# A change to a kernel

A Trainium2 kernel in raw Bass. Each change is traced through the code before it is run; then its result is given, and at the end why.

## The kernel

This version passes the check below. Parts that the changes do not touch are left out, as marked.

~~~python
from contextlib import ExitStack
import numpy as np
import concourse.bass as bass
from concourse import mybir
ALU = mybir.AluOpType
ACT = mybir.ActivationFunctionType
AX = mybir.AxisListType
F32 = mybir.dt.float32
F32R = mybir.dt.float32r
BF16 = mybir.dt.bfloat16
I32 = mybir.dt.int32
U32 = mybir.dt.uint32
B, S, D = 4, 512, 512
H, NOPE, ROPE, VD, LORA = 16, 128, 64, 128, 128
E, SH, F = 16, 2, 256
P = 128
DC = D // P
FC = F // P
TB = S // P
NT = B * TB
# ... lines 21 to 27 left out
NBLK = (B * S * TOP - E) // PB + E
NE = E + SH
VECS = 6
class Chain:
    def __init__(self, eng, sem, base=0):
        self.eng, self.sem, self.base, self.n = eng, sem, base, 0
    def after(self, ins):
        ins.then_inc(self.sem, 1)
        self.wait()
    def wait(self):
        self.n += 1
        self.eng.wait_ge(self.sem, self.base + self.n)
class Kernel:
    def __init__(self, nc, ctx, ins, out):
        self.nc, self.ctx, self.out = nc, ctx, out
        self.ins = ins
        self.sems = []
        d = lambda name, shape, dt: nc.dram_tensor(name, shape, dt, kind="Internal").ap()
        self.mod_d = d("mod_d", [B, VECS * D], F32)
        self.wqk_d = d("wqk_d", [H, P, 2, DC, P], F32)
        self.hT_d = d("hT_d", [B, P, DC, 2, S], F32)
        self.cT_d = d("cT_d", [B, P, 2, S], F32)
        self.kpe_d = d("kpe_d", [B, P, 2, S], F32)
        self.c_d = d("c_d", [B, P, TB, 2, P], F32)
        self.qpe_d = d("qpe_d", [B, H * HALF // P, P, P // HALF, S], F32)
# ... lines 53 to 57 left out
        self.h2_d = d("h2_d", [B * S, D], F32)
        self.h2T_d = d("h2T_d", [P, DC, 2, S], F32)
        self.y_d = d("y_d", [NBLK * PB, D], F32)
        self.ident = self.sb("ident", [P, P], F32)
    def sb(self, name, shape, dt, ctx=None):
        return (ctx or self.ctx).enter_context(self.nc.sbuf_tensor(name, shape, dt))
    def ps(self, name, shape, dt, ctx):
        return ctx.enter_context(self.nc.psum_tensor(name, shape, dt))
    def sem(self, name):
        self.sems.append(self.nc.alloc_semaphore(name=name))
        return self.sems[-1]
# ... lines 69 to 73 left out
def split3(nc, out, pairs):
    last = None
    for n, (sh, sl, mh, ml) in enumerate(pairs):
        nc.tensor.matmul(out, sh, mh, start=n == 0, stop=False)
        nc.tensor.matmul(out, sh, ml, start=False, stop=False)
        last = nc.tensor.matmul(out, sl, mh, start=False, stop=n == len(pairs) - 1)
    return last
class Front:
    def __init__(self, K, ctx):
        sb = lambda n, s, d: K.sb(n, s, d, ctx)
        self.x0 = sb("f_x0", [P, TB, D], F32)
        self.mask = sb("f_mask", [P, S], BF16)
        self.st = sb("f_st", [P, TB, 6], F32)
        self.mv = sb("f_mv", [P, TB, 2], F32)
# ... lines 88 to 93 stand in the diff
    def stats(self, nc, dve, b, x, seen):
        ch = Chain(dve, self.dch, b * (2 * TB))
# ... lines 96 to 106 left out
    def norm(self, nc, dve, b, x):
        dve.wait_ge(self.rstd_ok, b + 1)
        for t in range(TB):
            m = nc.vector.tensor_scalar(x[:, t], x[:, t], self.mv[:, t, 0:1], self.rs[:, t:t + 1], ALU.subtract, ALU.mult)
# ... lines 111 to 114 left out
class Batch:
    def __init__(self, K, ctx, hT):
        self.hT = hT
        self.cT = K.sb("a_cT", [P, 2, 2, S], F32R, ctx)
        self.kpe = K.sb("a_kpe", [P, 2, 2, S], F32R, ctx)
        self.cv = K.sb("a_cv", [P, TB, 2, P], F32R, ctx)
        self.wqk = K.sb("a_wqk", [P, 2, 2, DC, P], F32R, ctx)
        self.qpe = K.sb("a_qpe", [P, 2, S], F32R, ctx)
# ... lines 123 to 128 left out
        self.K = K
# ... lines 130 to 135 left out
    def raw(self, sp, b, e, q, shared):
        g_, w_, d_ = ("sg", "sw1", "sw2") if shared else ("rg", "rw1", "rw2")
        one = bass.ds(e, 1)
        row = slice(q * P, (q + 1) * P)
        f_, o = slice(q // 2 * P, (q // 2 + 1) * P), q % 2 * (D // 2)
        ins = self.K.ins
        for n, src in enumerate((ins["L0_ffn_" + g_][one, row, :], ins["L0_ffn_" + w_][one, row, :],
                                 ins["L0_ffn_" + d_][one, f_, o:o + D // 2])):
            sp.dma_start(self.rw[:, b, n * F:(n + 1) * F], src.rearrange("a p f -> (a p) f")).then_inc(self.raw_in[b], 16)
    def stored(self, eng):
        for u in range(2):
            eng.wait_ge(self.out_h[u], 16 * (B // 2 + 1 - u))
            eng.wait_ge(self.out_q[u], 16 * (B * TB // 2 + 1))
            eng.wait_ge(self.out_s[u], 32 * (H // 2))
        eng.wait_ge(self.out_k, 16 * (P // HALF + 1) * B)
        eng.wait_ge(self.out_c, 16 * B)
class Weights:
    def __init__(self, K, ctx):
        sb = lambda n, s, d: K.sb(n, s, d, ctx)
        self.spare = sb("w_spare", [P, DC, 2, S], F32)
# ... lines 156 to 160 left out
        self.wqT = sb("w_wqT", [P, D], F32)
        self.kvT = sb("w_kvT", [P, KVD], F32)
# ... lines 163 to 169 stand in the diff
    NC = LORA + ROPE
    GH = P // HALF
    NG = H // GH
    KST = 16 * (GH + 1)
    FEW = B - 1
    assert NG == TB == DC == 4 and ROPE + ROPE == P and 1 + FEW * (NG + 1) == H
# ... lines 176 to 182 stand in the diff
        wpe = sb("p_wpe", [P, DC, 2, NG, 2, P], F32R)
        wc = sb("p_wc", [P, DC, 2, 2 * P], F32R)
        mc = sb("p_mc", [P, 2, 2, DC], F32)
        hT = [sb("p_hT", [P, DC, 2, S], F32R), A.hT[:, 0]]
        ck_ = sb("p_ck", [P, 2, 2, S], F32R)
        cr_ = sb("p_cr", [P, TB, 2, P], F32R)
        qs = sb("p_qs", [P, 2, 4, S], F32R)
        xs = [X.x0, N.x]
# ... lines 191 to 198 left out
        ck = lambda b, n: A.cT[:, 0] if b == FEW and n == 0 else ck_[:, n]
        cr = lambda b: cr_ if b < FEW else A.cv
        wcst = N.h[:, :, :].rearrange("p a n -> p (a n)")[:, 0:DC * NC].rearrange("p (c n) -> p c n", c=DC)
        wst = qs[:, :, :, :].bitcast(F32).rearrange("p a b n -> p (a b n)").rearrange("p (c n) -> p c n", c=DC)
        px = K.ps("p_px", [P, 2, S], F32, ctx)
        pc = K.ps("p_pc", [P, 2, S], F32, ctx)
        pq = K.ps("p_pq", [P, 2, 2, S], F32, ctx)
        pw, pm = pq[:, 1, 0], pq[:, 1, 1]
        pr = pc[0:B, 1]
        w_in, wc_in, t_in, w_hi, w_lo = (K.sem("p_w_in"), K.sem("p_wc_in"), X.t_in, K.sem("p_w_hi"), K.sem("p_w_lo"))
        x_n, x_t, mc_ok = X.x_n, K.sem("p_x_t"), K.sem("p_mc_ok")
# ... lines 210 to 214 left out
        out_h, out_q, out_k, out_c = A.out_h, A.out_q, A.out_k, A.out_c
        const_in, c_in, silu, cs_t, cs_ok = (K.sem("w_const_in"), K.sem("w_c_in"), K.sem("w_silu"), K.sem("w_cs_t"),
                                             K.sem("w_cs_ok"))
        wm_in = [K.sem("w_wm_in0"), K.sem("w_wm_in1")]
        row_mm, row_ok, col_t, col_ok = K.sem("w_row_mm"), K.sem("w_row_ok"), K.sem("w_col_t"), K.sem("w_col_ok")
        mask_in, mask_z, k_in = K.sem("w_mask_in"), K.sem("w_mask_z"), K.sem("p_k_in")
        mod_mm, mod_ev, mod_ok, dch = K.sem("w_mod_mm"), K.sem("w_mod_ev"), K.sem("w_mod_ok"), K.sem("w_dch")
        mod_out = [K.sem("w_mod_out0"), K.sem("w_mod_out1")]
        in_s, out_s = [K.sem("w_in0"), K.sem("w_in1")], A.out_s
        tr, ev, mm, s_hi, s_lo = K.sem("w_tr"), K.sem("w_ev"), K.sem("w_mm"), K.sem("w_hi"), K.sem("w_lo")
        def store_q(sp, b, g):
# ... lines 226 to 232 stand in the diff
                u = h % 2
                sp.dma_start(W.wq[:, u], K.ins["L0_attn_wq"].rearrange("(c p) n -> p c n", p=P)[
                    :, :, h * QD:h * QD + NOPE]).then_inc(in_s[u], 16)
                sp.dma_start(W.wkv[:, u], K.ins["L0_attn_wkv_b"][:, h * KVD:(h + 1) * KVD]).then_inc(in_s[u], 16)
                sp.dma_start(W.wo[:, u], K.ins["L0_attn_wo"][h * VD:(h + 1) * VD, :]).then_inc(in_s[u], 16)
            def load_mod(v):
                sp.dma_start(W.wm[:, v % 2], K.ins["L0_wmod"].rearrange("(c p) (v n) -> v p c n", p=P, n=D)[v]
                             ).then_inc(wm_in[v % 2], 16)
            def head(h):
# ... lines 242 to 246 left out
                sp.dma_start(K.wqk_d[h:h + 1].rearrange("a p s c n -> p (a s) (c n)"),
                             W.hl[:, u].bitcast(F32)).then_inc(out_s[u], 16)
                sp.dma_start(K.mhl_d[h // 2, :, u], W.ml[:, u].bitcast(F32)).then_inc(out_s[u], 16)
# ... lines 250 to 266 left out
            def store_mod(v):
                sp.wait_ge(mod_ok, v - 1)
                sp.dma_start(K.mod_d[:, v * D:(v + 1) * D], W.mrow[:, v % 2]).then_inc(mod_out[v % 2], 16)
            sp.dma_start(K.ident[:, :], K.ins["c_const"][0]).then_inc(const_in, 16)
            sp.dma_start(cs, K.ins["L0_c"]).then_inc(c_in, 16)
            load_x(0)
            load_mod(0)
            sp.dma_start(wcst[:, :, :], K.ins["L0_attn_wkv_a"].rearrange("(c p) n -> p c n", p=P)).then_inc(wc_in, 16)
            load_mod(1)
            load(0)
            wqv = K.ins["L0_attn_wq"].rearrange("(c p) (h q) -> p c h q", p=P, q=QD)
            for c in range(DC):
                sp.dma_start(wst[:, c].rearrange("p (h q) -> p h q", q=ROPE), wqv[:, c, :, NOPE:QD]).then_inc(w_in, 16)
            sp.dma_start(maskf, K.ins["c_const"][1]).then_inc(mask_in, 16)
            load_x(1)
            load(1)
            sp.dma_start(N.rows[:, :, :], K.ins["c_rope"].rearrange("a p n -> p a n")).then_inc(t_in, 16)
            sp.wait_ge(row_mm, 2)
            load_mod(2)
            load_mod(3)
            head(0)
            for b in range(FEW):
# ... lines 289 to 295 left out
                for g in range(NG):
# ... lines 297 to 299 left out
                        store_k(b)
                    elif g == 2:
# ... lines 302 to 312 stand in the diff
                sp.wait_ge(out_s[u], 32 * (H // 2))
                sp.wait_ge(mod_out[u], 16 * (len(MODS) // 2))
            for i in range(2):
# ... lines 316 to 321 stand in the diff
            store_q(sp, b, 0)
            sp.wait_ge(out_q[0], 16 * (b * NG // 2 + 2))
            for i in range(2):
                A.load_q(sp, i, i)
# ... lines 326 to 329 left out
        def gpsimd(pool):
# ... lines 331 to 338 left out
            nc.gpsimd.memset(X.half[:, :], -0.5).then_inc(X.pch, 1)
            pool.wait_ge(X.pch, 1)
            X.rstd(nc, pool, 0)
            nc.gpsimd.memset(X.mask[:, 0:S - P], 0.0).then_inc(mask_z, 1)
            pool.wait_ge(mask_in, 16)
            nc.gpsimd.tensor_copy(X.mask[:, S - P:S], maskf).then_inc(mask_z, 1)
            X.rstd(nc, pool, 1)
            for b in range(B):
                for g in range(NG):
                    add(b, g)
                    if g == NG - 1 and b + 2 < B:
                        X.rstd(nc, pool, b + 2)
                    q_low(b, g)
            pool.wait_ge(q_lo, B * NG)
        def scalar(act):
# ... lines 354 to 365 left out
            def take(h):
                act.wait_ge(tr, h + 1)
                nc.scalar.activation(W.wqT[:, :], pw, ACT.Copy).then_inc(ev, 1)
                nc.scalar.activation(W.kvT[:, :], pm[:, 0:KVD], ACT.Copy).then_inc(ev, 1)
            def high(h):
# ... lines 371 to 374 left out
                nc.scalar.activation(W.hl[:, u, 0], pw, ACT.Copy).then_inc(s_hi, 1)
                nc.scalar.activation(W.ml[:, u, 0], pm, ACT.Copy).then_inc(s_hi, 1)
# ... lines 377 to 439 left out
        def vector(dve):
            ch = Chain(dve, dch)
            def columns(b):
                nc.vector.tensor_copy(mc[:, b % 2], modcol[:, batch(b)]).then_inc(mc_ok, 1)
            def stats(b):
                X.stats(nc, dve, b, xs[b % 2], (b % 2, b // 2 * 16 + 16))
            def norm(b):
                X.norm(nc, dve, b, xs[b % 2])
                columns(b)
            def h_whole_low(b, c):
                v = b % 2
                dve.wait_ge(h_hi, b * DC + c + 1)
                nc.vector.tensor_scalar(hf[:, c % 2], px[:, c % 2], mc[:, v, 1, c:c + 1], mc[:, v, 0, c:c + 1],
                                        ALU.mult, ALU.add).then_inc(h_full, 1)
                dve.wait_ge(h_full, b * DC + c + 1)
                nc.vector.tensor_tensor(hT[v][:, c, 1], hf[:, c % 2], hT[v][:, c, 0].bitcast(F32), ALU.subtract).then_inc(h_lo, 1)
            def low(h):
                u = h % 2
                dve.wait_ge(s_hi, 2 * h + 1)
                nc.vector.tensor_tensor(W.hl[:, u, 1], pw, W.hl[:, u, 0].bitcast(F32), ALU.subtract).then_inc(s_lo, 1)
                dve.wait_ge(s_hi, 2 * h + 2)
                nc.vector.tensor_tensor(W.ml[:, u, 1], pm, W.ml[:, u, 0].bitcast(F32), ALU.subtract).then_inc(s_lo, 1)
# ... lines 462 to 475 stand in the diff
                    ch.after(nc.vector.tensor_scalar(m, m, 0.25, None, ALU.max))
                    ch.after(nc.vector.tensor_tensor(m, m, W.msgn[:, :], ALU.mult))
                dve.sem_inc(mod_ok, 1)
# ... lines 479 to 481 left out
            def rope_key(b):
                dve.wait_ge(cp, b * 2 + 2)
                dve.wait_ge(rot, b * NG + 1)
                nc.vector.tensor_tensor(qc[:, 0, 0], pc[:, 1], tab[:, 2], ALU.mult)
                nc.vector.tensor_tensor(qc[ROPE:P, 1, 0], pc[0:ROPE, 1], tab[0:ROPE, 3], ALU.mult)
                nc.vector.tensor_tensor(qc[0:ROPE, 1, 0], pc[ROPE:P, 1], tab[ROPE:P, 3], ALU.mult).then_inc(k_rd, 1)
# ... lines 488 to 496 left out
            def rotate(b, g):
# ... lines 498 to 500 left out
                for k in range(2):
                    m = nc.vector.tensor_tensor(qc[:, k], src, tab[:, k:k + 1].broadcast_to([P, 2, S]), ALU.mult)
                m.then_inc(q_rd, 1)
            dve.sem_inc(q_rd, 2)
            for credit in (r_lo, k_rd, rot):
                dve.sem_inc(credit, 1)
# ... lines 507 to 513 stand in the diff
            nc.vector.tensor_copy(W.mrow[:, 0], pw[0:B]).then_inc(row_ok, 1)
            dve.wait_ge(w_hi, 5)
            nc.vector.tensor_tensor(wc[:, :, 1, 0:P], wcst[:, :, 0:LORA], wc[:, :, 0, 0:P].bitcast(F32), ALU.subtract).then_inc(w_lo, 1)
# ... lines 517 to 523 left out
            nc.vector.tensor_scalar(W.mrow[:, 1], pm[0:B], 1.0, None, ALU.add).then_inc(row_ok, 1)
# ... lines 525 to 540 left out
            for b in range(B):
# ... lines 542 to 546 left out
                for g in range(NG):
# ... lines 548 to 558 left out
                    if (b, g) in MODS:
                        mod_row(MODS[b, g])
# ... lines 561 to 563 left out
        def tensor(pe):
# ... lines 565 to 584 left out
            def transposes(h):
# ... lines 586 to 589 left out
                for c in range(DC):
                    nc.tensor.transpose(pw[:, c * P:(c + 1) * P], W.wq[:, u, c], K.ident[:, :])
                for n in range(2):
                    t = nc.tensor.transpose(pm[:, n * P:(n + 1) * P], W.wkv[:, u, n * P:(n + 1) * P], K.ident[:, :])
                t.then_inc(tr, 1)
            def products(h):
                pe.wait_ge(ev, 2 * h + 2)
                for c in range(DC):
                    nc.tensor.matmul(pw[:, c * P:(c + 1) * P], W.wqT[:, c * P:(c + 1) * P], W.kvT[:, 0:P], start=True, stop=True)
                nc.tensor.matmul(pm, W.kvT[:, P:2 * P], W.wo[:, h % 2], start=True, stop=True).then_inc(mm, 1)
            def mod(b, v):
                pe.wait_ge(k_rd, b + 2)
                if v > 2:
# ... lines 603 to 609 stand in the diff
                return product(pq[:, s, e], b, lambda c, w: wpe[:, c, w, g, e])
            pe.wait_ge(const_in, 16)
            pe.wait_ge(silu, 2)
            for c in range(DC):
                t = nc.tensor.transpose(pw[:, c * B:(c + 1) * B], csg[:, c * P:(c + 1) * P], K.ident[0:B, 0:B])
            t.then_inc(cs_t, 1)
            pe.wait_ge(cs_ok, 1)
# ... lines 617 to 623 stand in the diff
                    x_trans(0, 0)
                    x_trans(0, 1)
            pe.wait_ge(row_ok, 2)
            for v in range(2):
                for c in range(DC):
                    o = (v * DC + c) * B
                    t = nc.tensor.transpose(pc[:, 0, o:o + B], W.mrow[:, v, c * P:(c + 1) * P], K.ident[0:B, 0:B])
# ... lines 631 to 636 left out
            for b in range(FEW):
# ... lines 638 to 640 left out
                if b:
                    pe.wait_ge(mod_ev, min(2 * b, len(MODS)))
                latent(b, 1)
                products(head_l(b))
                for g in range(NG):
# ... lines 646 to 652 left out
                    if (b, g) in MODS:
                        mod(b, MODS[b, g])
# ... lines 655 to 672 left out
class SecondNorm:
    def __init__(self, K, ctx):
        self.K = K
        sb = lambda n, s, d: K.sb(n, s, d, ctx)
# ... lines 677 to 693 left out
    def prepare(self, pool):
        nc, ins = self.K.nc, self.K.ins["L0_ffn_sb2"]
        self.chain = Chain(pool, self.pch)
        self.cleared()
        self.chain.after(nc.gpsimd.memset(self.half[:, :], -0.5))
        for e in range(SH):
            pool.dma_start(self.t[:, e], ins[e:e + 1, :].broadcast_to([P, D])).then_inc(self.loaded, 16)
# ... lines 701 to 705 left out
    def load(self, pool, b):
        K = self.K
        pool.dma_start(self.x[:, :, :], K.ins["L0_attn_x"][b].rearrange("(t p) n -> p t n", p=P)).then_inc(self.loaded, 16)
        pool.dma_start(self.rows[:, :, :].rearrange("p v n -> p (v n)"),
                       K.mod_d[b:b + 1, 2 * D:6 * D].broadcast_to([P, 4 * D])).then_inc(self.loaded, 16)
    def steps(self, pool, b):
        K, nc, tt = self.K, self.K.nc, self.K.nc.gpsimd.tensor_tensor
        ch = self.chain
        x, t, h = self.x, self.t, self.h
        def tiles(out, a, b_, op, sem):
            for i in range(TB):
                ins = tt(out[:, i:i + 1], a[:, i:i + 1], b_(i), op)
                if sem is ch.sem:
                    ins.then_inc(sem, 1)
# ... lines 720 to 722 left out
            else:
                ins.then_inc(sem, 1)
        row = lambda v: lambda i: self.rows[:, v:v + 1].broadcast_to([P, 1, D])
        tile_of = lambda src: lambda i: src[:, i:i + 1]
        tiles(t, self.acc, row(0), ALU.mult, ch.sem)
# ... lines 728 to 731 left out
        for i in range(TB):
            nc.gpsimd.tensor_scalar(self.h[:, i], self.x[:, i], self.mv[:, i, 0:1], self.rs[:, i:i + 1],
                                    ALU.subtract, ALU.mult).then_inc(ch.sem, 1)
            ch.n += 1
        pool.wait_ge(ch.sem, ch.base + ch.n)
        tiles(h, h, row(2), ALU.mult, ch.sem)
        tiles(h, h, row(1), ALU.add, ch.sem)
        pool.dma_start(K.h2_d[b * S:(b + 1) * S].rearrange("(t p) n -> p t n", p=P), h[:, :, :]).then_inc(self.h2_out, 16)
        tiles(t, h, lambda i: self.b2[:, :].unsqueeze(1).broadcast_to([P, 1, D]), ALU.add, ch.sem)
        tiles(t, t, row(3), ALU.mult, ch.sem)
        tiles(x, x, tile_of(t), ALU.add, ch.sem)
    def last_share(self, dve, i):
        if i == 0:
            dve.wait_ge(self.loaded, 16 * SH + 32 * B)
        self.K.nc.vector.tensor_tensor(self.acc[:, i], self.acc[:, i], self.rows[:, 0], ALU.mult)
# ... lines 747 to 763 left out
    def last_scaled(self, dve, h):
        dve.wait_ge(self.rstd_ok, 1)
        for i in range(TB):
            self.K.nc.vector.tensor_scalar(h[:, i], self.x[:, i], self.mv[:, i, 0:1], self.rs[:, i:i + 1],
                                           ALU.subtract, ALU.mult).then_inc(self.dch, 1)
    def last_modulated(self, dve, h, v, op, n, done=None):
        for i in range(TB):
            dve.wait_ge(self.dch, n * TB + i + 1)
            ins = self.K.nc.vector.tensor_tensor(h[:, i], h[:, i], self.rows[:, v], op).then_inc(self.dch, 1)
# ... lines 773 to 775 left out
    def last_base(self, ch, h, gate, i):
        tt = self.K.nc.vector.tensor_tensor
        ch.after(tt(h[:, i], h[:, i], self.b2[:, :], ALU.add))
        ch.after(tt(h[:, i], h[:, i], gate[:, :], ALU.mult))
# ... lines 780 to 792 left out
def stage_attention(K, N, X, A, front, rotated, mask_z):
    nc = K.nc
    front_sync, front_gpsimd, front_scalar, front_vector, front_tensor, last_query, last_rows = front
# ... lines 796 to 798 left out
    CW = 2 * F + D // 2
    EXTRA = SH * DC
    with ExitStack() as ctx:
        sb = lambda n, s, d: K.sb(n, s, d, ctx)
        hT, cT, kpe, cv = A.hT, A.cT, A.kpe, A.cv
        wqk, qpe, rw, w_in, q_in, raw_in = A.wqk, A.qpe, A.rw, A.w_in, A.q_in, A.raw_in
        qT = sb("a_qT", [P, 2, S], F32R)
# ... lines 806 to 816 stand in the diff
        psY = K.ps("a_psY", [P, 512], F32, ctx)
        psT = K.ps("a_psT", [P, 2, 512], F32, ctx)
        psS = K.ps("a_psS", [P, 3, 512], F32, ctx)
        psZ = K.ps("a_psZ", [P, 512], F32, ctx)
# ... lines 821 to 828 left out
        ot, ac = K.sem("a_ot"), K.sem("a_ac")
        mh_in = [K.sem("a_mh_in0"), K.sem("a_mh_in1")]
# ... lines 831 to 836 stand in the diff
                  (psT[:, 1], slice(OFF[3], OFF[3] + 4 * P), [(3, 0), (1, P)]),
                  (psX[:, 0:2 * P], slice(OFF[2], OFF[2] + 2 * P), [(2, 0)])]
        HALF_ = [(slice(0, 2 * P), [(0, 0, 2), (1, 0, 1)]), (slice(2 * P, S), [(0, 2, 2), (1, 1, 2), (2, 0, 2), (3, 0, 1)])]
        ends = [psS[:, 2], psZ[:, :]]
# ... lines 841 to 879 left out
        with nc.Block() as block:
            @block.sync
            def _(sp):
                load_w = lambda g, u: A.load_w(sp, g, u)
                load_q = lambda g, u: A.load_q(sp, g, u)
                raw = lambda b, e, q, shared: A.raw(sp, b, e, q, shared)
                def load_m(n, v):
                    sp.dma_start(mh[:, v].rearrange("p u s n -> p (u s n)").bitcast(F32),
                                 K.mhl_d[bass.ds(n % PAIRS, 1)].rearrange("a p u s n -> (a p) (u s n)")).then_inc(mh_in[v], 16)
                def keep(b, e, q):
                    one, o = bass.ds(e, 1), q % 2 * (D // 2)
                    sp.dma_start(K.w1s_d[one, :, q].rearrange("a p s f -> (a p) s f"),
                                 ws[:, b, :, 0:2 * F].bitcast(F32)).then_inc(ws_out[b], 16)
                    sp.dma_start(K.w2s_d[one, :, q // 2, :, o:o + D // 2].rearrange("a p s n -> (a p) s n"),
                                 ws[:, b, :, 2 * F:CW].bitcast(F32)).then_inc(ws_out[b], 16)
                def head(g, e, v, u, early, phase, more):
# ... lines 896 to 901 left out
                    if u and early > 1:
# ... lines 903 to 922 left out
                            raw(u, e + v, (q + 2) % 4, False)
                def four(m, early, phase, ends=False):
# ... lines 925 to 931 stand in the diff
                load_w(2, 0)
                last_rows(sp)
                A.stored(sp)
# ... lines 935 to 950 left out
            def _(pool):
# ... lines 952 to 957 left out
                    pool.dma_start(kpe[:, s].rearrange("p s n -> p (s n)").bitcast(F32),
                                   K.kpe_d[b].rearrange("p s n -> p (s n)")).then_inc(b_in[s], 16)
# ... lines 960 to 968 stand in the diff
                load(1)
                pool.wait_ge(h_in[1], 16)
# ... lines 971 to 994 left out
                pool.dma_start(N.h[:, :, :], K.h2_d[0:S].rearrange("(t p) n -> p t n", p=P)).then_inc(K.rows_in, 16)
                pool.wait_ge(N.loaded, 16 * SH + 32 * B)
            @block.scalar
            def _(act):
                def exps(g):
                    for i in range(TB):
                        act.wait_ge(mx, g * 4 + i + 1)
                        nc.scalar.activation(pr[i], pr[i], ACT.Exp, bias=nmax[:, i:i + 1], scale=-1.0,
                                             accum_out=rsum[:, i:i + 1]).then_inc(ex, 1)
                def shares(g):
                    act.wait_ge(rc, g + 1)
                    for i in range(TB):
                        nc.scalar.activation(pr[i], pr[i], ACT.Copy, scale=rinv[:, i:i + 1]).then_inc(nr, 1)
# ... lines 1008 to 1010 left out
                def o_high(n, half, bank=psY[:, :]):
                    act.wait_ge(pv, n * 2 + half + 1)
                    nc.scalar.activation(oT[:, :, 0, HALF_[half][0]], two_of(bank), ACT.Copy).then_inc(o_hi, 1)
# ... lines 1014 to 1017 left out
                def split_high(b, i):
                    act.wait_ge(raw_in[b], (i // 2) * 48 + 48)
                    act.wait_ge(ws_out[b], (i // 2) * 32 + 32)
                    nc.scalar.activation(ws[:, b, 0], rw[:, b], ACT.Copy).then_inc(sp_hi, 1)
                def pair(n, v, early, last, phase, _):
                    for u in range(2):
                        g = n * 2 + u
# ... lines 1025 to 1033 stand in the diff
                            q_high(g + 1)
                        for c in todo[1:]:
                            split_high(*c)
                        if not u and early:
# ... lines 1038 to 1045 left out
                for half in range(2):
                    o_high(B * PAIRS - 1, half, (psY if half == 0 else psX)[:, :])
            @block.vector
            def _(dve):
# ... lines 1050 to 1056 left out
                def softmax(g, between):
                    for i in range(TB):
# ... lines 1059 to 1061 left out
                        nc.vector.tensor_tensor_reduce(out=pr[i], in0=score[i][:, 0:w], in1=mask[:, S - w:S], scale=-1.0,
                                                       scalar=3e38, op0=ALU.add, op1=ALU.min,
                                                       accum_out=nmax[:, i:i + 1]).then_inc(mx, 1)
# ... lines 1065 to 1070 stand in the diff
                                                   op0=ALU.mult, op1=ALU.subtract).then_inc(q_lo, 1)
                def o_low(n, half, bank=psY[:, :]):
                    cols = HALF_[half][0]
                    dve.wait_ge(o_hi, n * 2 + half + 1)
                    nc.vector.tensor_tensor(oT[:, :, 1, cols], two_of(bank), oT[:, :, 0, cols].bitcast(F32),
# ... lines 1076 to 1080 left out
                def split_low(b, i):
                    dve.wait_ge(sp_hi, i + 1)
                    nc.vector.tensor_tensor(ws[:, b, 1], rw[:, b], ws[:, b, 0].bitcast(F32), ALU.subtract).then_inc(sp_lo, 1)
                def add_out(n, t, src=psZ[:, :]):
# ... lines 1085 to 1088 left out
                def pair(n, v, early, last, phase, norm):
                    for u in range(2):
                        g = n * 2 + u
                        todo = chunks(g, u, phase)
                        first = u and early
                        softmax(g, lambda: add_out(n - 1, 1) if first else None)
                        if early and not u:
                            o_low(n - 1, 0)
# ... lines 1097 to 1102 stand in the diff
                            add_out(n - 1, 2)
                        for c in todo[1:]:
                            split_low(*c)
                        if first and not last:
                            add_out(n - 1, 3, psY[:, :])
                        if early and not u:
# ... lines 1109 to 1117 left out
                for half in range(2):
                    o_low(B * PAIRS - 1, half, (psY if half == 0 else psX)[:, :])
# ... lines 1120 to 1127 left out
            def _(pe):
# ... lines 1129 to 1149 left out
                def values(n, half, bank=psY[:, :], ahead=0):
# ... lines 1151 to 1157 left out
                    for m, (j, i, k, cs, ps) in enumerate(parts):
                        o = OFF[j] + i * P
# ... lines 1160 to 1165 stand in the diff
                        for j, o in parts:
                            for i in range(j, TB):
                                m = nc.tensor.transpose(dst[:, o + (i - j) * P:o + (i - j + 1) * P],
                                                        pr[i][:, j * P:(j + 1) * P], K.ident[:, :])
                        m.then_inc(pt, 1)
                def output(n, v, t, dst=psZ[:, :], ahead=0):
# ... lines 1172 to 1175 left out
                    split3(nc, dst, [(oT[:, u, 0, q], oT[:, u, 1, q], mh[:, v, u, 0], mh[:, v, u, 1])
                                           for u in range(2)]).then_inc(ot, 1)
                def pair(n, v, early, last, *_):
# ... lines 1179 to 1184 stand in the diff
                            else:
# ... lines 1186 to 1191 stand in the diff
                                if not last:
                                    output(n - 1, 1 - v, 3, psY[:, :], 1)
# ... lines 1194 to 1209 left out
def stage_ffn(K, N, w1):
# ... lines 1211 to 1221 left out
    with ExitStack() as ctx:
        sb = lambda n, s, d, c=ctx: K.sb(n, s, d, c)
        w2 = sb("s_w2", [P, SH, FC, 2, D], F32R)
        ring1 = sb("s_ring1", [P, B, DC, 2, S], F32R)
# ... lines 1226 to 1229 left out
        late = ring1[:, 1]
        ys = sb("s_y", [P, 2, D], F32)
        gbr = sb("s_gb", [P, D], F32)
        with ExitStack() as own:
            lt = sb("s_lt", [2 * E, S], F32, own)
# ... lines 1235 to 1252 left out
        row = sb("s_row", [P, 2], F32)
# ... lines 1254 to 1284 left out
        before = small[:, E:E + E * E].rearrange("p (e f) -> p e f", f=E)
# ... lines 1286 to 1292 left out
        pg = K.ps("s_pg", [P, 2, 2, S], F32, ctx)
        po = K.ps("s_po", [P, 2, D], F32, ctx)
        px = K.ps("s_px", [P, S], F32, ctx)
        pl = K.ps("s_pl", [P, S], F32, ctx)
        pr, pn = pl[:, NT * E:2 * NT * E], pl[:, 0:E]
        py = pl[:, 0:FC * PB]
        pgf = pg[:, :, :, :].rearrange("p a b n -> p (a b) n")
        final = {LAST: [po[:, 0], po[:, 1], px[:, :], pl[:, :]], 2: [pg[:, 0, 0], pg[:, 0, 1], pg[:, 1, 0], pg[:, 1, 1]]}
        sem = lambda n: K.sem("s_" + n)
# ... lines 1302 to 1341 left out
        with nc.Block() as block:
            @block.sync
            def _(sp):
                def rows(b, s):
                    sp.dma_start(hx[:, s], K.h2_d[b * S:(b + 1) * S].rearrange("(t p) n -> p t n", p=P)).then_inc(hx_in[s], 16)
# ... lines 1347 to 1355 left out
                def gbs(b):
                    sp.dma_start(gbr[:, :], K.mod_d[b:b + 1, 5 * D:6 * D].broadcast_to([P, D])).then_inc(gb_in, 16)
# ... lines 1358 to 1360 left out
                sp.dma_start(waf[:, :, :], K.ins["L0_ffn_wa"].rearrange("(c p) e -> p c e", p=P)).then_inc(wa_in, 16)
                sp.dma_start(bst[0:SH], K.ins["L0_ffn_sgb"]).then_inc(wa_in, 16)
                sp.dma_start(bst[SH:2 * SH], K.ins["L0_ffn_sb1"]).then_inc(wa_in, 16)
# ... lines 1364 to 1366 left out
                sp.dma_start(small, K.ins["c_small"].broadcast_to([P, NS])).then_inc(c_in, 16)
                sp.dma_start(row[:, 0:1], K.ins["c_row"]).then_inc(c_in, 16)
                sp.dma_start(trif, K.ins["c_const"][2]).then_inc(c_in, 16)
# ... lines 1370 to 1378 left out
                sp.dma_start(K.h2_d[LAST * S:B * S].rearrange("(t p) n -> p t n", p=P), h3[:, :, :]).then_inc(h3_out, 16)
                for p in (0, 32):
                    for n, (name, o) in enumerate((("rgb", 0), ("rb1", F))):
                        sp.dma_start(braw[p:p + E, 0, o:o + F], K.ins["L0_ffn_" + name]).then_inc(br_in, 16)
                    sp.dma_start(braw[p:p + E, 1], K.ins["L0_ffn_rb2"]).then_inc(br_in, 16)
# ... lines 1384 to 1433 left out
                for b in range(B):
                    sp.dma_start(gb4[:, b], K.mod_d[b:b + 1, 5 * D:6 * D].broadcast_to([P, D])).then_inc(g4_in, 16)
# ... lines 1436 to 1447 left out
            def _(pool):
# ... lines 1449 to 1453 left out
                for n in range(NP):
                    nc.gpsimd.tensor_scalar(spots[:, n], line, low[:, n // NT, n % NT:n % NT + 1], ids[:, n % NT:n % NT + 1],
                                            ALU.is_equal, ALU.mult).then_inc(spots_ok, 1)
# ... lines 1457 to 1592 left out
            def _(dve):
# ... lines 1594 to 1600 left out
                def times(b, m):
# ... lines 1602 to 1604 left out
                    v.scalar_tensor_tensor(out=ys[:, m % 2], in0=pg[:, m % 2, 1], scalar=bT[:, m % FC, SH + m // FC:SH + m // FC + 1],
                                           in1=ys[:, m % 2], op0=ALU.add, op1=ALU.mult).then_inc(y_ok, 1)
# ... lines 1607 to 1609 left out
                def update(b, t):
# ... lines 1611 to 1615 left out
                    tt_(ys[:, t % 2], po[:, t % 2], gbr[:, :], ALU.mult).then_inc(so_ok, 1)
# ... lines 1617 to 1660 left out
                def last_spots(ns):
                    for n in ns:
                        v.tensor_scalar(spots[:, n], line, low[:, n // NT, n % NT:n % NT + 1], ids[:, n % NT:n % NT + 1],
                                        ALU.is_equal, ALU.mult).then_inc(last_ok, 1)
# ... lines 1665 to 1766 left out
                def step(j, u):
# ... lines 1768 to 1771 left out
                    tt_(y2[:, u % 2], pg[:, u % 2, 0, F:2 * F], y2[:, u % 2], ALU.mult).then_inc(em, 1)
# ... lines 1773 to 1791 left out
                def combine(its):
                    n = done[0]
                    for i in its:
                        t = turns[i]
                        dve.wait_ge(a_ok, i + 1)
                        v.scalar_tensor_tensor(out=at[:, i % NA], in0=got[i % NG][:, i % (NG // 2) * TOP + 1], scalar=wt[:, 1, t:t + 1],
                                               in1=at[:, i % NA], op0=ALU.mult, op1=ALU.add).then_inc(cch, 1)
                    for k, i in enumerate(its):
                        dve.wait_ge(cch, n + k + 1)
                        tt_(at[:, i % NA], at[:, i % NA], gb4[:, turns[i] // TB], ALU.mult).then_inc(cch, 1)
# ... lines 1802 to 1808 left out
                def weighted(i):
                    dve.wait_ge(a_ok, i + 1)
                    v.scalar_tensor_tensor(out=at[:, i % NA], in0=got[i % NG][:, i % (NG // 2) * TOP + 1],
                                           scalar=wt[:, 1, turns[i]:turns[i] + 1], in1=at[:, i % NA],
                                           op0=ALU.mult, op1=ALU.add).then_inc(cch, 1)
                    done[0] += 1
                def finish(i):
# ... lines 1816 to 1821 left out
                    tt_(a, a, gb4[:, b], ALU.mult).then_inc(cch, 1)
# ... lines 1823 to 2095 left out
def program(nc, ins, out):
    with ExitStack() as ctx:
        K = Kernel(nc, ctx, ins, out)
        K_N = ExitStack()
        with K_N:
            N = SecondNorm(K, K_N)
            with ExitStack() as own:
                W = Weights(K, own)
# ... lines 2104 to 2106 left out
            with ExitStack() as att:
                A = Batch(K, att, hT)
                X = Front(K, att)
# ... lines 2110 to 2115 left out
def constants():
# ... lines 2117 to 2126 left out
    row = np.arange(P, dtype=np.float32)[:, None]
    return {"c_rope": rope, "c_const": const, "c_small": small, "c_row": row}
def kernel(**inputs):
# ... lines 2130 to 2132 left out
    arrays, ins = {}, {}
    for name, a in [(n, inputs[n]) for n in _INS] + list(constants().items()):
        a = np.ascontiguousarray(a)
        arrays[f"in_{name}"] = a
        ins[name] = nc.dram_tensor(f"in_{name}", a.shape, mybir.dt.from_np(a.dtype), kind="ExternalInput").ap()
# ... lines 2138 to 2141 left out
~~~

## The check

Each version is built for the chip and then run in the instruction-level simulator with its race detector on. The run must end, and the outputs must be finite and agree with the reference within bounds. A version can fail by a data race, a semaphore race, a deadlock, NaN or inf, wrong values, a read of memory that it has not written, or a refusal by the build. The simulator fills memory that was never written with NaN and refuses most reads of bytes that still belong to an earlier tile.

## Change 1, to the kernel above

~~~diff
--- before.py
+++ after.py
@@ -88,6 +88,7 @@
         self.ve = sb("f_ve", [P, TB], F32)
         self.rs = sb("f_rs", [P, TB], F32)
         self.half = sb("f_half", [P, TB], F32)
+        self.csT = sb("f_csT", [P, DC, B], F32)
         self.x_in, self.t_in = [K.sem("p_x_in0"), K.sem("p_x_in1")], K.sem("p_t_in")
         self.pch, self.dch, self.step_v = K.sem("p_pch"), K.sem("p_dch"), K.sem("p_step_v")
         self.var_ok, self.rstd_ok, self.x_n = K.sem("p_var_ok"), K.sem("p_rstd_ok"), K.sem("p_x_n")
@@ -163,7 +164,6 @@
         self.wm = sb("w_wm", [P, 2, DC, D], F32)
         self.mrow = sb("w_mrow", [B, 2, D], F32)
         self.msgn = sb("w_msgn", [B, D], F32)
-        self.csT = sb("w_csT", [P, DC, B], F32)
 def stage_front(K, N, X, A, W, modcol):
     nc = K.nc
     NQ = H * ROPE
@@ -176,7 +176,7 @@
     batch = lambda f: (f + 1) % B
     head_l = lambda b: 1 + b * (NG + 1)
     head_g = lambda b, g: head_l(b) + 1 + g
-    MODS = {(0, 1): 2, (0, 3): 3, (1, 1): 4, (1, 3): 5}
+    MODS = {(0, 1): 2, (0, 3): 3}
     CHUNKS = {0: [0], 1: [1], 2: [2, 3], 3: []}
     with ExitStack() as ctx:
         sb = lambda n, s, d: K.sb(n, s, d, ctx)
@@ -226,7 +226,7 @@
             sp.wait_ge(q_lo, b * NG + g + 1)
             sp.dma_start(K.qpe_d[batch(b), g].rearrange("p k n -> p (k n)"),
                          qs[:, g % 2].rearrange("p k n -> p (k n)").bitcast(F32)).then_inc(out_q[g % 2], 16)
-        def sync(sp):
+        def sync(sp, late):
             def load_x(b):
                 sp.dma_start(xs[b % 2][:, :, :], K.ins["L0_attn_x"][batch(b)].rearrange("(t p) n -> p t n", p=P)).then_inc(X.x_in[b % 2], 16)
             def load(h):
@@ -302,11 +302,7 @@
                         store_c(b)
                     head(head_g(b, g))
                     if (b, g) in MODS:
-                        v = MODS[b, g]
-                        if v + 2 < VECS:
-                            sp.wait_ge(mod_mm, v - 1)
-                            load_mod(v + 2)
-                        store_mod(v)
+                        store_mod(MODS[b, g])
             b = FEW
             store_q(sp, b - 1, NG - 1)
             for u in range(2):
@@ -316,6 +312,7 @@
                 A.load_w(sp, i, i)
                 A.raw(sp, i, 0, i, False)
             sp.wait_ge(k_lo, b + 1)
+            late()
             for k in range(GH):
                 sp.dma_start(A.kpe[k::GH, 0].rearrange("p s n -> p (s n)").bitcast(F32),
                              ck_[k * HALF:(k + 1) * HALF, 1].rearrange("p s n -> p (s n)").bitcast(F32)).then_inc(k_in, 16)
@@ -462,14 +459,9 @@
             def mod_row(v):
                 m = W.mrow[:, v % 2]
                 dve.wait_ge(mod_mm, v - 1)
-                if v >= 4:
-                    dve.wait_ge(mod_out[v % 2], 16)
-                if v == 4:
-                    nc.vector.tensor_scalar(m, pr, 1.0, None, ALU.add).then_inc(mod_ev, 1)
-                else:
-                    nc.vector.tensor_copy(m, pr).then_inc(mod_ev, 1)
+                nc.vector.tensor_copy(m, pr).then_inc(mod_ev, 1)
                 dve.wait_ge(mod_ev, v - 1)
-                if v in (2, 5):
+                if v == 2:
                     ch.after(nc.vector.tensor_scalar(W.msgn[:, :], m, 0.0, 2.0, ALU.is_ge, ALU.mult))
                     ch.after(nc.vector.tensor_scalar(W.msgn[:, :], W.msgn[:, :], -1.0, None, ALU.add))
                     ch.after(nc.vector.tensor_tensor(m, m, W.msgn[:, :], ALU.mult))
@@ -507,7 +499,7 @@
             dve.wait_ge(silu, 1)
             nc.vector.tensor_tensor(csg, csg, cs, ALU.mult).then_inc(silu, 1)
             dve.wait_ge(cs_t, 1)
-            nc.vector.tensor_copy(W.csT[:, :, :], pw[:, 0:DC * B].rearrange("p (c b) -> p c b", b=B)).then_inc(cs_ok, 1)
+            nc.vector.tensor_copy(X.csT[:, :, :], pw[:, 0:DC * B].rearrange("p (c b) -> p c b", b=B)).then_inc(cs_ok, 1)
             stats(0)
             X.norm(nc, dve, 0, xs[0])
             dve.wait_ge(row_mm, 1)
@@ -603,7 +595,7 @@
                     pe.wait_ge(mod_ev, v - 2)
                 pe.wait_ge(wm_in[v % 2], v // 2 * 16 + 16)
                 for c in range(DC):
-                    m = nc.tensor.matmul(pr, W.csT[:, c], W.wm[:, v % 2, c], start=c == 0, stop=c == DC - 1)
+                    m = nc.tensor.matmul(pr, X.csT[:, c], W.wm[:, v % 2, c], start=c == 0, stop=c == DC - 1)
                 m.then_inc(mod_mm, 1)
             def queries(b, g, e):
                 s = g % 2 if b == FEW else 0
@@ -617,7 +609,7 @@
             for v, row in enumerate((pw, pm)):
                 pe.wait_ge(wm_in[v], 16)
                 for c in range(DC):
-                    m = nc.tensor.matmul(row[0:B], W.csT[:, c], W.wm[:, v, c], start=c == 0, stop=c == DC - 1)
+                    m = nc.tensor.matmul(row[0:B], X.csT[:, c], W.wm[:, v, c], start=c == 0, stop=c == DC - 1)
                 m.then_inc(row_mm, 1)
                 if v == 0:
                     pe.wait_ge(x_n, 1)
@@ -806,11 +798,14 @@
         prs = sb("a_pr", [P, TB * (TB + 1) // 2 * P], F32)
         pr = [prs[:, i * (i + 1) // 2 * P:(i + 1) * (i + 2) // 2 * P] for i in range(TB)]
         pT = sb("a_pT", [P, 2, 2, NPT], F32R)
+        stat = sb("a_stat", [P, 4, TB], F32)
+        mrow = sb("a_mrow", [B, 2, D], F32)
+        nmax, rsum, rinv = stat[:, 0], stat[:, 1], stat[:, 2]
+        wm = sb("a_wm", [P, 2, DC, D], F32)
+        mh = sb("a_mh", [P, 2, 2, 2, D], F32R)
+        oT = sb("a_oT", [P, 2, 2, S], F32R)
         ws = sb("a_ws", [P, 2, 2, CW], F32R)
-        stat = sb("a_stat", [P, 4, TB], F32)
-        nmax, rsum, rinv = stat[:, 0], stat[:, 1], stat[:, 2]
-        oT = sb("a_oT", [P, 2, 2, S], F32R)
-        mh = sb("a_mh", [P, 2, 2, 2, D], F32R)
+        msgn = wm[0:B, 0, 0]
         acc = N.acc
         mask = X.mask
         psX = K.ps("a_psX", [P, 512], F32, ctx)
@@ -831,6 +826,9 @@
         ws_out = [K.sem("a_ws_out0"), K.sem("a_ws_out1")]
         sp_hi, sp_lo = K.sem("a_sp_hi"), K.sem("a_sp_lo")
         step_d = K.sem("a_step_d")
+        wm_in, mod_mm, mod_ev = [K.sem("a_wm_in0"), K.sem("a_wm_in1")], K.sem("a_mod_mm"), K.sem("a_mod_ev")
+        mod_ch, mod_out = K.sem("a_mod_ch"), K.sem("a_mod_out")
+        spare_bank = [psZ[0:B, :], psY[0:B, :]]
         N.sems("a_")
         score = [psS[:, 0, 0:P], psS[:, 0, P:3 * P], psS[:, 1, 0:3 * P], psS[:, 2, :]]
         groups = [(psT[:, 0], slice(0, 4 * P), [(0, 0)]),
@@ -925,7 +923,11 @@
                     for v in range(2):
                         for u in range(2):
                             head(m * 4 + v * 2 + u, m, v, u, min(early + v, 4), phase, not (ends and v))
-                front_sync(sp)
+                def load_wm():
+                    for u in range(2):
+                        sp.dma_start(wm[:, u], K.ins["L0_wmod"].rearrange("(c p) (v n) -> v p c n", p=P, n=D)[4 + u]
+                                     ).then_inc(wm_in[u], 16)
+                front_sync(sp, load_wm)
                 for v in range(2):
                     load_m(v, v)
                 sp.wait_ge(qp, 1)
@@ -960,9 +962,20 @@
                 def load_c(b):
                     pool.dma_start(cv[:, :, :, :].rearrange("p t s n -> p (t s n)").bitcast(F32),
                                    K.c_d[b].rearrange("p t s n -> p (t s n)")).then_inc(c_in, 16)
+                def signs():
+                    ch, m = Chain(pool, mod_ch), mrow[:, 1]
+                    pool.wait_ge(mod_ev, 2)
+                    ch.after(nc.gpsimd.tensor_scalar(msgn, m, 0.0, 2.0, ALU.is_ge, ALU.mult))
+                    ch.after(nc.gpsimd.tensor_scalar(msgn, msgn, -1.0, None, ALU.add))
+                    ch.after(nc.gpsimd.tensor_tensor(m, m, msgn, ALU.mult))
+                    ch.after(nc.gpsimd.tensor_scalar(m, m, 0.25, None, ALU.max))
+                    ch.after(nc.gpsimd.tensor_tensor(m, m, msgn, ALU.mult))
+                    pool.dma_start(K.mod_d[:, 4 * D:6 * D], mrow[:, :, :].rearrange("b v n -> b (v n)")).then_inc(mod_out, 16)
                 front_gpsimd(pool)
                 N.prepare(pool)
+                signs()
                 pool.wait_ge(pv, 2)
+                pool.wait_ge(mod_out, 16)
                 N.load(pool, 0)
                 pool.wait_ge(pv, 3)
                 A.stored(pool)
@@ -1025,9 +1038,9 @@
                         todo = chunks(g, u, phase)
                         exps(g)
                         if not u and early:
-                            if early == 1:
-                                A.stored(act)
                             o_high(n - 1, 0)
+                        if not early and not u:
+                            A.stored(act)
                         split_high(*todo[0])
                         shares(g)
                         if not (last and u):
@@ -1065,6 +1078,12 @@
                     between()
                     dve.wait_ge(ex, g * 4 + 4)
                     nc.vector.reciprocal(rinv, rsum).then_inc(rc, 1)
+                def mod_row(u):
+                    dve.wait_ge(mod_mm, u + 1)
+                    if u:
+                        nc.vector.tensor_copy(mrow[:, u], spare_bank[u]).then_inc(mod_ev, 1)
+                    else:
+                        nc.vector.tensor_scalar(mrow[:, u], spare_bank[u], 1.0, None, ALU.add).then_inc(mod_ev, 1)
                 def q_low(g):
                     dve.wait_ge(q_hi, g + 1)
                     nc.vector.scalar_tensor_tensor(out=qT[:, 1], in0=psX[:, :], scalar=SCALE, in1=qT[:, 0].bitcast(F32),
@@ -1097,6 +1116,8 @@
                         split_low(*todo[0])
                         if not (last and u):
                             q_low(g + 1)
+                        if not early:
+                            mod_row(u)
                         if early and not u:
                             add_out(n - 1, 0)
                         if first:
@@ -1160,6 +1181,11 @@
                         last = nc.tensor.matmul(two_of(bank)[:, :, (2 - k) * P:2 * P], cv[:, j, cs],
                                                 pT[:, :, ps, o:o + k * P], start=m == 0, stop=m == len(parts) - 1)
                     last.then_inc(pv, 1)
+                def mod(u):
+                    pe.wait_ge(wm_in[u], 16)
+                    for c in range(DC):
+                        m = nc.tensor.matmul(spare_bank[u], X.csT[:, c], wm[:, u, c], start=c == 0, stop=c == DC - 1)
+                    m.then_inc(mod_mm, 1)
                 def transposes(g):
                     pe.wait_ge(nr, g * 4 + 4)
                     for k, (dst, _, parts) in enumerate(groups):
@@ -1179,6 +1205,8 @@
                     for u in range(2):
                         g = n * 2 + u
                         scores(g, u)
+                        if early == 1 and not u:
+                            pe.wait_ge(mod_ev, 2)
                         if early:
                             if u:
                                 output(n - 1, 1 - v, 1)
@@ -1186,6 +1214,8 @@
                                 values(n - 1, 0)
                         if not (last and u):
                             qproj(g + 1, 1 - u, g)
+                        if not early:
+                            mod(u)
                         if early:
                             if u:
                                 output(n - 1, 1 - v, 2)
~~~

### Trace

1. Hunks in order.
- `Front` gains `csT` [P,DC,B], 64 bytes per partition; `Weights` loses it.
- `MODS` shrinks to rows 2 and 3.
- `sync` takes `late`; its `load_mod(v + 2)` branch goes.
- `late()` runs after `sp.wait_ge(k_lo, b + 1)`.
- The front `mod_row` loses rows 4 and 5.
- The writer and both PE readers use `X.csT`.
- Attention buffers are reordered: `a_mrow` and `a_wm` added, `ws` last, `msgn` a view of `wm`.
- Six semaphores and `spare_bank` (psZ, psY) appear.
- `load_wm` loads weight columns 4 and 5.
- Pool gets `signs` and a `mod_out` wait.
- ACT's `A.stored` moves from `early == 1` to `not early and not u`.
- DVE gets `mod_row(u)`, PE gets `mod(u)` and a `mod_ev` wait.

2. Front counts. Row 2 stores to `mod_out[0]`, row 3 to `mod_out[1]`. The wait `16 * (len(MODS) // 2)` is now 16, exactly one store each. PE's `min(2*b, len(MODS))` gives 2 for b=1 and 2, and DVE makes two `mod_ev` increments in batch 0. `store_mod(3)` waits `mod_ok` 2, and two calls give two. The removed waits `mod_out[v % 2], 16` protected the second use of `mrow` slots, which no longer happens. Slots 0 and 1 of `W.wm` get columns 0,1 and then 2,3; PE waits 32 for v=2 and v=3. These agree.

3. Values. Row 4 needs +1 and row 5 the sign and clamp treatment. `mod_row(0)` adds 1.0 to psZ, whose matmuls read `wm[:, 0]`, column block 4. `mod_row(1)` copies row 5, and `signs` works on `mrow[:, 1]` with the same five operations. The store to `mod_d[:, 4*D:6*D]` flattens (v n) in that order. The arithmetic is unchanged. Pool operands are SBUF only and start at partition 0, so GpSimd never touches PSUM.

4. Ordering of `signs`. Pool waits `mod_ev` 2; DVE increments it twice, in order, once per copy. By then both matmul groups are complete, since each copy waits `mod_mm`. So `msgn = wm[0:B, 0, 0]` overwrites weights already read. Each step is followed by `ch.after`, the last also before the DMA. `N.load(pool, 0)` follows `pool.wait_ge(mod_out, 16)`, so the DRAM read is ordered.

5. Could PE, DVE and pool wait in a ring? PE in pair 0, u=0: scores(0), qproj(1), mod(0), transposes. DVE: softmax(0), split_low, q_low(1), mod_row(0). `mod(0)` needs only `wm_in[0]`, issued in `front_sync`. In u=1, `mod(1)` follows qproj(2). In pair 1 PE waits `mod_ev` 2, which needs only DVE's pair 0. Pool waits `mod_ev` 2 before `pv` 2, and that comes from a later `values`. No ring there.

6. Is ACT's earlier `A.stored` a ring? It wants `out_q[u]` at 144, so the last query rows must be stored. `last_rows(sp)` comes after `sp.wait_ge(qp, 1)`, and ACT reaches `stored` after exps(0), by which time scores(0) has run. If `qp` counts the projections, the first is already done. The last store needs pool's `q_low`, inside `front_gpsimd` before any wait on attention. The placement of `last_query` is left out; the printed lines show no dependence on ACT's pair 0.

7. PSUM. Allocation in order gives front px banks 0-1, pc 2-3, pq 4-7; attention psX 0, psY 1, psT 2-3, psS 4-6, psZ 7. psZ was `pq[:, 1, 1]`. The last rotation reads two banks in one instruction, and scores(0) writes psS bank 6, its twin, before `mod(0)` on the same PE queue. So the ordering needed for scores covers bank 7. psY is written by `mod(1)` and next by values(0,0), behind `pe.wait_ge(mod_ev, 2)`. psZ's next writer is output(0,...), later still. No second accumulation group is open in either bank.

8. SBUF placement, assuming stacked allocation and qT, prs, pT first. Front: wpe 0-32768, wc to 40960, mc to 41024, hT to 57408, ck_ to 65600, cr_ to 69696, qs to 86080. Attention: pT ends at 29696, stat 29760, mrow 33856, wm 50240, mh 66624, oT 74816, ws 87104. The old mh also began at 29696+12288+64+8192 = 50240, so its loads hit the same bytes.

9. `load_wm` writes 33856-50240: wc, mc and part of p_hT. PE reads of wc end with the last latent, and `k_lo` 4 follows it. wpe ends below 33856, so pending queries are untouched. `mrow` crosses wpe's tail but is written only after `mod_mm`, which follows PE's front work. Open question: the batch-2 store of p_hT, counted by `out_h[0]`. No printed SP wait before `late()` names it; the loop's left-out lines may. The old `ws` ended at 41984, 960 bytes into p_hT, and was written in pair 0 before ACT's old `A.stored`. An earlier ordering is thus likely, but not closed on the printed lines.

10. `ws` now lies over qs and its pending stores. ACT's `A.stored` precedes the first `split_high`, and DVE's `split_low` waits `sp_hi`. oT lies over cr_ and qs; `o_high` follows that same wait, and `o_low` waits `o_hi`. Both close. W's old region is loaded only after `out_s` and `mod_out`; `X.csT` lies in Front, alive throughout, and is written before `cs_ok`.

11. Space. ident 512, N about 43008 for its large buffers, A about 71680, X about 9456, attention 87104: near 211760, against about 212992 usable. Small left-out buffers take a few hundred bytes. It seems to fit, though N's sizes are partly inferred and the total cannot be fully formed.

12. Weighing. Values, counts, banks and queue order close. The riskiest new access is the DMA into `a_wm` over p_hT, held by `sp.wait_ge(k_lo, b + 1)` for engine reads; for the store it is still the open question of step 9. A race there is the main alternative, then space. The forecast is a pass.

Verdict before the run: it passes the check (chance of passing: 66 in 100).

### Result

The version passed the check. It also gave the right result on a Trainium2 chip.

## Why change 1 passed

A near version failed with a data race:

~~~text
RaceCondition: Single-core race (core 0)
WRITE(a_pr) without proper synchronization with prior op READ(p_qs) which is Pool instruction #57, but this WRITE is only synchronized with Pool instructions through #56.
Prior Instruction I-1092 :  PL TensorTensor wait:S[p_q_hi]>=15 out=[dt.float32r@p_qs_set+512:[[4096, 128], [1024, 2], [1, 512]]] in=[dt.float32@n_h_set:[[2048, 128], [1, 1024]], dt.float32@p_qs_set:[[4096, 128], [1024, 2], [1, 512]]] op=AluOpType.subtract  update:S[p_q_lo]++1
[cut]
~~~

From that version to this one:

~~~diff
--- before.py
+++ after.py
@@ -796,14 +796,14 @@
         wqk, qpe, rw, w_in, q_in, raw_in = A.wqk, A.qpe, A.rw, A.w_in, A.q_in, A.raw_in
         qT = sb("a_qT", [P, 2, S], F32R)
+        prs = sb("a_pr", [P, TB * (TB + 1) // 2 * P], F32)
+        pr = [prs[:, i * (i + 1) // 2 * P:(i + 1) * (i + 2) // 2 * P] for i in range(TB)]
         pT = sb("a_pT", [P, 2, 2, NPT], F32R)
         stat = sb("a_stat", [P, 4, TB], F32)
+        mrow = sb("a_mrow", [B, 2, D], F32)
         nmax, rsum, rinv = stat[:, 0], stat[:, 1], stat[:, 2]
-        oT = sb("a_oT", [P, 2, 2, S], F32R)
         wm = sb("a_wm", [P, 2, DC, D], F32)
         mh = sb("a_mh", [P, 2, 2, 2, D], F32R)
-        prs = sb("a_pr", [P, TB * (TB + 1) // 2 * P], F32)
-        pr = [prs[:, i * (i + 1) // 2 * P:(i + 1) * (i + 2) // 2 * P] for i in range(TB)]
+        oT = sb("a_oT", [P, 2, 2, S], F32R)
         ws = sb("a_ws", [P, 2, 2, CW], F32R)
-        mrow = sb("a_mrow", [B, 2, D], F32)
         msgn = wm[0:B, 0, 0]
         acc = N.acc
@@ -1039,7 +1039,7 @@
                         exps(g)
                         if not u and early:
-                            if early == 1:
-                                A.stored(act)
                             o_high(n - 1, 0)
+                        if not early and not u:
+                            A.stored(act)
                         split_high(*todo[0])
                         shares(g)
~~~

The change reorders the attention buffers over front buffers still in use, so each new overlap needs an order. With offsets from the stage's base, `a_pr` follows `qT` at 4096 to 9216, over `p_wpe` (0 to 32768), whose last readers on the printed lines are the query matmuls. Softmax writes `pr` after the score matmuls on the same PE queue; the wait itself is left out.

In the near version `a_pr` came after `mh`, at 65600 to 70720. `p_qs` starts at 69696, so 1024 bytes overlapped: columns 256 to 511 of `pr[3]`. Pool instruction #57, waiting `p_q_hi` for 15, is `q_low` of batch 3, group 2. It reads the high half of slot 0, 69696 to 71744 for its first row, which covers all 1024 bytes. The writer is likely the `tensor_tensor_reduce` with `out=pr[i]`, ordered with Pool only through #56.

`ws` and `oT` do cover `p_qs` here (74816 to 87104 and 66624 to 74816). `A.stored(act)` now stands before the first `split_high`. It waits `out_q[u]` for 144, and those stores wait on `q_lo`. The near version had it in pair 1, after pair 0's `ws` writes: likely a second race there, not run. The deciding rule, that a write needs proper synchronization with another engine's prior read of overlapping bytes, comes from the message.

The trace in hindsight. The forecast was right. Step 10 carries most of it: `ws` and `oT` over `p_qs`, closed by `A.stored` ahead of `split_high`. Step 8 lists "qT, prs, pT first" but never asks what `pr` overlies or why softmax may write there, which is the point the near version fails on. One detail of step 2 is false: the removed `mod_out` waits protected the third use of each `W.mrow` slot, by rows 4 and 5. The second use, by rows 2 and 3 after rows 0 and 1, still happens. The conclusion stands, since the third use is what went away. The map of step 8 recounts to 87104, and step 11 to 211760. Step 6 rested on the unseen placement of `last_query` and step 11 on inferred sizes, and step 9 left open what orders the batch-2 `p_hT` store. The passing check settles the order and space for the simulator, and the chip run gave right values. Neither shows what orders the `p_hT` store.

To carry over. When buffers of a later stage are reordered over live buffers of an earlier one, lay out both maps in bytes and, for each buffer's first writers, find the wait or explicit drain that covers the last readers and writers of those bytes, including buffers whose own line did not change.
